# Macaron transformer block: ternary FFN, causal rotary attention, ternary FFN

A Trainium2 kernel in raw Bass, and a series of changes to it. Each change is traced through the code, then its result is given.

Every engine runs its own copy of one unrolled loop over `k`, and helpers such as `proj_unit`, `a_unit`, `b_unit` and `ctx_half` say which unit of work, at which lag, an engine issues in a step. PE projects q and k into `pp`, ACT copies them to t1, and Pool applies the rotary step. DVE takes row maxima from the `pa` banks, and ACT turns the scores in `pb` into `probs`, which holds four places. PE sums `probs` into `psum` and multiplies it with the values into `acc`. ACT, DVE and Pool then build each context half in the single buffer `cf` and split it into `ch` and `cl`; semaphore counts order all of it, across engines and, where needed, within one.

## The inputs

The reference program's inputs, by name, type and shape:

~~~text
L0_attn_x: float32 [2, 1024, 512]
L0_attn_w_q: float32 [512, 512]
L0_attn_w_k: float32 [512, 512]
L0_attn_w_v: float32 [512, 512]
L0_attn_w_o: float32 [512, 512]
L0_ffn_weight: float32 [512, 512]
L0_ffn_bias: float32 [512]
L0_ffn_ln_gamma: float32 [512]
L0_ffn_ln_beta: float32 [512]
~~~

## The kernel

This version passes the check below. Parts that the changes do not touch are left out, as marked.

~~~python
from contextlib import ExitStack
import concourse.bass as bass
from concourse import mybir
F32 = mybir.dt.float32
F16 = mybir.dt.float16
ALU = mybir.AluOpType
ACT = mybir.ActivationFunctionType
AX = mybir.AxisListType
BATCH, T, C, HEADS = 2, 1024, 512, 16
D = C // HEADS
P = 128
TILES = T // P
CC = C // P
HALF = 512
BLOCKS = T // HALF
GH = P // D
GROUPS = HEADS // GH
SETS = 3
LN_EPS = 1e-5
Q_EPS = 1e-5
W_SCALE = 64.0
QK_SCALE = 16.0
CTX_SCALE = 16.0
EXP_SCALE = float(D) ** -0.5 / (QK_SCALE * QK_SCALE)
MAX_SCALE = 2048.0
MASK_ROW = 3 * D
MAX_ROW = MASK_ROW + TILES
ROWS_A = MAX_ROW
ROWS_B = MAX_ROW + 2
STEPS = 48
ALL = BATCH * GROUPS
A_START, B_START = 11, 20
SUM_LAG, PV_LAG = 5, 7
P_PLACES = 4
SLOTS = [(0,), (1,), (2,), (3,), (4, 5), (6,), (7,), (8,), (9,), (10, 11)]
MAX_PLACE = 5
A_ORDER = [(i, half) for i in range(TILES) for half in range(i // 4 + 1)]
A_UNITS = len(A_ORDER)
B_ORDER = [(half, j) for half in range(BLOCKS) for j in range(4 * half + 4)]
B_END = STEPS * (ALL + 1) + B_START + STEPS
LAST_STEP = B_END + PV_LAG + 6
O0_START = STEPS * ALL
O1_START = B_END - 20
CTX_STEPS = [B_START + STEPS * (g + 3) + 10 for g in range(GROUPS)]
def macaron(nc, x, w_q, w_k, w_v, w_o, w_f, bias, gamma, beta, cos_t, sin_t, ident_in, ident16_in,
            q_rows, k_rows, spread, out):
    ctx = ExitStack()
    with ctx:
        def sb(name, shape, dt):
            return ctx.enter_context(nc.sbuf_tensor(name, shape, dt))
        def sem(name):
            return ctx.enter_context(nc.semaphore(name))
        def each(name):
            return [sem(f"{name}{b}") for b in range(BATCH)]
        def dram(name, shape, dt):
            return nc.dram_tensor(name, shape, dt, kind="Internal").ap()
# ... lines 57 to 90 left out
        def flat(tile, n):
            part = tile[:, :, :] if n is None else tile[:, n, :, :]
            return part.rearrange("p h t -> p (h t)").bitcast(F32).rearrange("p (a b) -> p a b", a=4)
        y_big = big[:, 0:4096].rearrange("p (b t c) -> p b t c", b=2, t=4)
        f_big = big[:, 4096:8192].rearrange("p (b c n) -> p b c n", b=BLOCKS, c=CC)
# ... lines 96 to 100 left out
        col_h, col_l = [xh, ch], [xl, cl]
        resid = [[rows[0][:, 4 * bl:4 * bl + 4, :] for bl in range(BLOCKS)], [flat(qst, 0), flat(kst, 0)]]
        stage = [flat(kst, 0), flat(qst, 0), flat(qst, 1), flat(qst, 2)]
        wf_s = flat(cl, None)
        wtg = xl[:, 0:2, :].rearrange("p a t -> p (a t)").rearrange("p (a b) -> p a b", a=4)
        x1_dram = [dram(f"x1_{b}", (P, TILES, C), F32) for b in range(BATCH)]
        xh_dram, xl_dram = dram("xh_1", (P, CC, T), F16), dram("xl_1", (P, CC, T), F16)
        ch_dram, cl_dram = dram("ch_0", (P, GROUPS, T), F16), dram("cl_0", (P, GROUPS, T), F16)
        bank = [ctx.enter_context(nc.psum_tensor(f"bank{i}", [P, HALF], F32)) for i in range(8)]
        pa = bank[0:3]
        pb = bank[3:5]
        acc = bank[5]
        psum = bank[6]
        pp = bank[7]
        pv = [bank[5], bank[6]]
        y1_bank = [bank[0:8], [bank[n % 5] for n in range(8)]]
        f1_bank = [bank[0:4] * 2, bank[3:5] * 4]
        x_bank = [bank[4:8] + bank[0:4], [bank[n % 3] for n in range(8)]]
        y3_bank = [bank[0:2] * 4, [bank[i] for i in (3, 4, 6, 3, 6, 3, 4, 6)]]
        f3_bank = [bank[0:2] * 4, [bank[i] for i in (4, 6, 3, 4, 3, 4, 6, 3)]]
        o_bank = [[bank[7]] * 8, [bank[7], bank[2]] * 2 + [bank[7], bank[5]] * 2]
        s_const = sem("s_const")
        s_tables = sem("s_tables")
        s_bias = sem("s_bias")
        s_brow = sem("s_brow")
        s_w = [sem(f"s_w{i}") for i in range(5)]
        s_rows = [sem(f"s_rows{i}") for i in range(2)]
        s_pool0 = sem("s_pool0")
        s_abs = sem("s_abs")
        s_tot = sem("s_tot")
        s_tern = sem("s_tern")
        s_wh = sem("s_wh")
        s_wl = sem("s_wl")
        s_x = [each(f"s_x{bl}_") for bl in range(BLOCKS)]
        s_link = sem("s_link")
        s_aggr = sem("s_aggr")
        s_var = sem("s_var")
        s_rstd = sem("s_rstd")
        s_y1 = each("s_y1_")
        s_ytr1 = each("s_ytr1_")
        s_f1 = each("s_f1_")
        s_fl1 = each("s_fl1_")
        s_ffn1 = each("s_ffn1_")
        s_up1 = each("s_up1_")
        s_y2 = each("s_y2_")
        s_xtr = each("s_xtr")
        s_xh = each("s_xh")
        s_xl = each("s_xl")
        s_v = each("s_v")
        s_vs = each("s_vs")
# ... lines 151 to 155 left out
        s_up3 = each("s_up3_")
        s_proj = sem("s_proj")
        s_copy = sem("s_copy")
        s_rot = sem("s_rot")
# ... lines 160 to 167 left out
        s_mtr = sem("s_mtr")
        s_mrows = sem("s_mrows")
        s_mdma = [sem(f"s_mdma{i}") for i in range(GH)]
        s_qb = sem("s_qb")
        s_eb = sem("s_eb")
        s_sum = sem("s_sum")
        s_pv = sem("s_pv")
        s_ln = sem("s_ln")
        s_rec = sem("s_rec")
        s_cf = sem("s_cf")
        s_ch = sem("s_ch")
        s_cl = sem("s_cl")
        s_o = each("s_o")
        s_oup = each("s_oup")
        s_x1out = [each(f"s_x1out{bl}_") for bl in range(BLOCKS)]
        s_x1in = each("s_x1in")
        s_xout = sem("s_xout")
        s_xin = [sem(f"s_xin{bl}") for bl in range(BLOCKS)]
        s_cout = [sem(f"s_cout{i}") for i in range(GROUPS)]
        s_cin = [sem(f"s_cin{bl}") for bl in range(BLOCKS)]
        s_out = sem("s_out")
        block = ctx.enter_context(nc.Block())
        def proj_unit(k, lag=0):
            g, r = divmod(k - lag, STEPS)
            if 0 <= g < ALL and r % A_UNITS < len(SLOTS):
                return g, r // A_UNITS, r % A_UNITS
        def proj_after(k, lag):
            u = proj_unit(k, lag)
            return u[:2] if u and u[2] == len(SLOTS) - 1 else None
        def v_unit(k, lag=0):
            n, i = divmod(k - lag, 6)
            if 0 <= n < BATCH * TILES:
                return n // TILES, n % TILES, i
        def o_unit(k, lag=0):
            r, i = divmod(k - lag - O0_START, 12)
            if 0 <= r < TILES and i < 6:
                return 0, r, i
        def o_late(k, lag=0):
            r, i = divmod(k - lag - O1_START, 6)
            if 0 <= r < 4:
                return 1, r, i
        def a_unit(k):
            g, r = divmod(k - A_START, STEPS)
            if 1 <= g <= ALL:
                return g - 1, r // A_UNITS, *A_ORDER[r % A_UNITS]
        def a_bank(u):
            return pa[(u + max(0, (u - MAX_PLACE) // A_UNITS)) % 3]
        def max_bank(n):
            return pa[(A_UNITS * (n + 1) + MAX_PLACE + n) % 3]
        def max_head(k, lag):
            t = a_unit(k - lag)
            return t[:2] if t and t[2:] == A_ORDER[-1] else None
        def b_unit(k):
            g, r = divmod(k - B_START, STEPS)
            if 2 <= g < ALL + 2:
                half, j = B_ORDER[r // GH]
                q0 = max(half * HALF, j * P)
                return g - 2, r // GH, r % GH, half, j, q0, (half + 1) * HALF - q0
        def pv_step(k, lag):
            t = b_unit(k - lag)
            return (t[0], t[1], *t[3:]) if t and t[2] == 0 else None
        def ctx_half(k, lag=1):
            s = pv_step(k - lag, PV_LAG)
            return (s[0], s[2]) if s and s[3] == 4 * s[2] + 3 else None
# ... lines 232 to 235 left out
        X_STEP = [32 + n for n in range(4)] + [44 + n for n in range(4)]
# ... lines 237 to 240 left out
        def product_part(starts, k):
            for r, at in enumerate(starts):
                if at <= k < at + 3:
                    return r, k - at
        @block.sync
        def _(sp):
            def load_x(b, bl):
                sp.dma_start(rows[b][:, 4 * bl:4 * bl + 4, :],
                             x[b, bl * HALF:(bl + 1) * HALF, :].rearrange("(t p) c -> p t c", p=P)).then_inc(s_x[bl][b], 16)
            def load_w(i, w):
                sp.dma_start(stage[i], w.rearrange("(a p) o -> p a o", p=P)).then_inc(s_w[i], 16)
            def mask_rows(first_set, last_set):
                for stack, first, last, const in ((qst, MASK_ROW, MAX_ROW, q_rows), (kst, MASK_ROW, ROWS_B, k_rows)):
                    sp.dma_start(stack[first:last, first_set:last_set, :, :].rearrange("r s h t -> r (s h) t"),
                                 const.rearrange("r (a t) -> r a t", a=1).broadcast_to(
                                     [last - first, (last_set - first_set) * GH, T])).then_inc(s_rows[min(first_set, 1)], 16)
            def residual_out(b, bl):
                sp.wait_ge(s_up1[b], 4 * bl + 4)
                sp.dma_start(x1_dram[b][:, 4 * bl:4 * bl + 4, :], rows[b][:, 4 * bl:4 * bl + 4, :]).then_inc(s_x1out[bl][b], 16)
            def columns_out(bl):
                cols = slice(bl * HALF, (bl + 1) * HALF)
                sp.wait_ge(s_xl[1], 4 * bl + 4)
                sp.dma_start(xh_dram[:, :, cols], ch[:, :, cols]).then_inc(s_xout, 16)
                sp.dma_start(xl_dram[:, :, cols], cl[:, :, cols]).then_inc(s_xout, 16)
            def columns_in(bl):
                cols = slice(bl * HALF, (bl + 1) * HALF)
                sp.wait_ge(s_xout, 64)
                sp.wait_ge(s_proj, 4 * 3 + 2 * bl + 2)
                sp.dma_start(xh[:, :, cols], xh_dram[:, :, cols]).then_inc(s_xin[bl], 16)
                sp.dma_start(xl[:, :, cols], xl_dram[:, :, cols]).then_inc(s_xin[bl], 16)
            def context_out(g):
                sp.wait_ge(s_cl, 2 * g + 2)
                sp.dma_start(ch_dram[:, g, :], ch[:, g, :]).then_inc(s_cout[g], 16)
                sp.dma_start(cl_dram[:, g, :], cl[:, g, :]).then_inc(s_cout[g], 16)
            def context_in(bl):
                cols = slice(bl * HALF, (bl + 1) * HALF)
                for g in range(GROUPS):
                    sp.wait_ge(s_cout[g], 32)
                sp.wait_ge(s_proj, 4 * 7 + 2 * bl + 2)
                sp.dma_start(xh[:, :, cols], ch_dram[:, :, cols]).then_inc(s_cin[bl], 16)
                sp.dma_start(xl[:, :, cols], cl_dram[:, :, cols]).then_inc(s_cin[bl], 16)
            def store(b, r):
                sp.wait_ge(s_up3[b], r + 1)
                sp.dma_start(out[b, r * P:(r + 1) * P, :], resid[b][r // 4][:, r % 4, :]).then_inc(s_out, 16)
# ... lines 285 to 291 left out
            load_w(2, w_v)
            sp.dma_start(cos_s[:, :], cos_t).then_inc(s_tables, 16)
            sp.dma_start(sin_s[:, :], sin_t).then_inc(s_tables, 16)
            load_w(3, w_o)
            sp.wait_ge(s_wl, 2)
# ... lines 297 to 299 left out
            for k in range(LAST_STEP):
                if u := proj_after(k, 11):
                    g, m = u
                    n = 4 * g + m
                    sp.wait_ge(s_rl, n + 1)
                    if n >= 2:
                        g2, m2 = divmod(n - 2, 4)
# ... lines 307 to 320 left out
                if e := max_head(k, 8):
                    g, h = e
                    n = GH * g + h
                    sp.wait_ge(s_mrows, n + 1)
                    sp.dma_start(qst[MAX_ROW:ROWS_B, g % SETS, h, :], mrows[:, n % 2, :]).then_inc(s_mdma[h], 16)
                for bl in range(BLOCKS):
                    if k == F1_STEP[4 * bl + 3] + 6:
# ... lines 328 to 355 left out
            for r in range(TILES):
                store(1, r)
            sp.wait_ge(s_out, 16 * BATCH * TILES)
        @block.gpsimd
        def _(pool):
# ... lines 361 to 365 left out
            def rstd_of(b, bl, i):
                cols = slice(4 * bl, 4 * bl + 4)
                pool.wait_ge(s_var, i)
                pool.tensor_tensor(rstd[:, b, cols], var_e[:, b, cols], half_neg[:, :], ALU.pow).then_inc(s_rstd, 1)
            rstd_of(0, 0, 1)
            rstd_of(0, 1, 2)
            pool.wait_ge(s_bias, 32)
            pool.wait_ge(s_rstd, 2)
            pool.tensor_scalar(bias_rows[0:1, :], cf[0:1, :], -1.0, None, ALU.mult).then_inc(s_brow, 1)
            pool.wait_ge(s_brow, 1)
            pool.tensor_scalar(cf[32:33, :], cf[32:33, :], -1.0, None, ALU.mult).then_inc(s_brow, 1)
            pool.wait_ge(s_brow, 2)
            pool.tensor_copy(bias_rows[32:33, :], cf[32:33, :]).then_inc(s_brow, 1)
            pool.wait_ge(s_brow, 3)
            pool.tensor_tensor(bias_rows[32:33, :], cf[32:33, :], bias_rows[32:33, :], ALU.subtract).then_inc(s_brow, 1)
            pool.wait_ge(s_brow, 4)
            rstd_of(1, 0, 3)
            rstd_of(0, 0, 4)
            rstd_of(1, 1, 5)
            rstd_of(0, 1, 6)
            roots = 6
            lows = 0
            for k in range(LAST_STEP):
                for bl in range(BLOCKS):
                    if k == S2_STEP[bl] + 1:
                        rstd_of(1, bl, 7 + bl)
                        roots = 7 + bl
                    if k == S3_STEP[bl] + 1:
                        rstd_of(0, bl, 9 + bl)
                        roots = 9 + bl
                if u := proj_after(k, 2):
                    n = 4 * u[0] + u[1]
                    cols = slice(u[1] // 2 * HALF, (u[1] // 2 + 1) * HALF)
                    pool.wait_ge(s_copy, n + 1)
                    if n == 0:
                        pool.wait_ge(s_tables, 32)
                    else:
                        pool.wait_ge(s_rl, n)
                    pool.wait_ge(s_rstd, roots)
                    if lows:
                        pool.wait_ge(s_cl, lows)
                    for first in (0, P // 2):
                        other = P // 2 - first
                        pool.tensor_tensor(rot[first:first + P // 2, n % 2, :], t1[other:other + P // 2, n % 2, :],
                                           sin_s[other:other + P // 2, cols], ALU.mult).then_inc(s_rot, 1)
                        pool.wait_ge(s_rot, 3 * n + (2 if first else 1))
                    pool.tensor_tensor(t1[:, n % 2, :], t1[:, n % 2, :], cos_s[:, cols], ALU.mult).then_inc(s_rot, 1)
                    pool.wait_ge(s_rot, 3 * n + 3)
                    pool.tensor_tensor(t1[:, n % 2, :], t1[:, n % 2, :], rot[:, n % 2, :], ALU.add).then_inc(s_rope, 1)
                if u := proj_after(k, 9):
                    n = 4 * u[0] + u[1]
                    pool.wait_ge(s_rh, n + 1)
                    pool.tensor_tensor(rhl[:, n % 2, 1, :], t1[:, n % 2, :], rhl[:, n % 2, 0, :], ALU.subtract
                                       ).then_inc(s_rl, 1)
                if c := ctx_half(k, 5):
                    g, half = c
                    cols = slice(half * HALF, (half + 1) * HALF)
                    pool.wait_ge(s_ch, 2 * g + half + 1)
                    if g == 0:
                        pool.wait_ge(s_xout, 64)
                    if g >= GROUPS:
                        pool.wait_ge(s_cout[g - GROUPS], 32)
                    pool.tensor_tensor(cl[:, g % GROUPS, cols], cf[:, :], ch[:, g % GROUPS, cols], ALU.subtract).then_inc(s_cl, 1)
                    lows = 2 * g + half + 1
            rstd_of(1, 0, 11)
            rstd_of(1, 1, 12)
            pool.wait_ge(s_rstd, 12)
        @block.scalar
        def _(act):
            nc.scalar.preload_act_table_set("natural_log_exp_and_others")
            act.dma_start(ident[:, :], ident_in).then_inc(s_const, 16)
            act.dma_start(gam[:, :], gamma).then_inc(s_const, 16)
            act.dma_start(bet[:, :], beta).then_inc(s_const, 16)
            act.dma_start(ident16[:, :], ident16_in).then_inc(s_const, 16)
            act.dma_start(cf[0:1, :], bias).then_inc(s_bias, 16)
            act.dma_start(cf[32:33, :], bias).then_inc(s_bias, 16)
            def weight_high(i):
                act.wait_ge(s_w[i], 16)
                nc.scalar.activation(wh[:, i, :, :], stage[i], ACT.Copy, scale=W_SCALE).then_inc(s_wh, 1)
            def scale_shift(src, f_high, f_full, done):
                nc.scalar.activation(f_high, src[:, :], ACT.Identity, bias=bet[:, cc:cc + 1], scale=gam[:, cc:cc + 1])
                nc.scalar.activation(f_full, src[:, :], ACT.Identity, bias=bet[:, cc:cc + 1], scale=gam[:, cc:cc + 1]
                                     ).then_inc(done, 1)
            def columns1(b, n):
                nonlocal cc
                bl, cc = divmod(n, CC)
                act.wait_ge(s_ytr1[b], n + 1)
                if b:
                    act.wait_ge(s_fl1[0], n + 1)
                scale_shift(y1_bank[b][n], col_h[b][:, cc, bl * HALF:(bl + 1) * HALF], f1[b][bl][:, cc, :], s_f1[b])
            def columns3(b, n):
                nonlocal cc
                bl, cc = divmod(n, CC)
                act.wait_ge(s_ytr3[b], n + 1)
                if b:
                    act.wait_ge(s_ffn3[0], 4 * bl + 4)
                    act.wait_ge(s_pv, 12 * ALL)
                elif bl:
                    act.wait_ge(s_fl3[0], n - 3)
                scale_shift(y3_bank[b][n], xh[:, cc, bl * HALF:(bl + 1) * HALF], f3[b][bl][:, cc, :], s_f3[b])
            def x_high(b, n):
                bl, c2 = divmod(n, CC)
                act.wait_ge(s_xtr[b], n + 1)
                nc.scalar.activation(col_h[b][:, c2, bl * HALF:(bl + 1) * HALF], x_bank[b][n][:, :], ACT.Copy).then_inc(s_xh[b], 1)
            cc = 0
            weight_high(0)
# ... lines 472 to 479 left out
            for k in range(LAST_STEP):
# ... lines 481 to 490 left out
                if (v := v_unit(k, 1)) and v[2] == 5:
                    b, r, i = v
                    act.wait_ge(s_v[b], r + 1)
                    act.wait_ge(s_x1out[r // 4][b], 16)
                    nc.scalar.activation(rows[b][:, r, :], pv[r % 2][:, :], ACT.Copy, scale=1.0 / W_SCALE).then_inc(s_vs[b], 1)
                if u := proj_after(k, 1):
                    n = 4 * u[0] + u[1]
                    act.wait_ge(s_proj, n + 1)
                    if n >= 2:
                        act.wait_ge(s_rl, n - 1)
                    nc.scalar.activation(t1[:, n % 2, :], pp[:, :], ACT.Copy).then_inc(s_copy, 1)
                if t := b_unit(k):
                    g, st, h, half, j, q0, n = t
                    u = STEPS * g + GH * st + h
                    act.wait_ge(s_qb, u + 1)
                    if 12 * g + st >= P_PLACES:
                        act.wait_ge(s_pv, 12 * g + st + 1 - P_PLACES)
                    nc.scalar.activation(probs[:, st % P_PLACES, h, 0:n], pb[u % 2][:, 0:n], ACT.Exp,
                                         scale=EXP_SCALE).then_inc(s_eb, 1)
                if e := max_head(k, 7):
                    n = GH * e[0] + e[1]
                    act.wait_ge(s_mtr, n + 1)
                    if n >= 2:
                        g2, h2 = divmod(n - 2, GH)
                        act.wait_ge(s_mdma[h2], (g2 + 1) * 16)
                    nc.scalar.activation(mrows[:, n % 2, :], max_bank(n)[0:2 * TILES, 0:P // 2].bitcast(F16), ACT.Copy).then_inc(s_mrows, 1)
                if u := proj_after(k, 8):
                    n = 4 * u[0] + u[1]
                    act.wait_ge(s_rope, n + 1)
                    if n >= 2:
                        act.wait_ge(s_spread[n % 2], (n // 2) * 32)
                    nc.scalar.activation(rhl[:, n % 2, 0, :], t1[:, n % 2, :], ACT.Copy).then_inc(s_rh, 1)
                if c := ctx_half(k, 0):
                    n = 2 * c[0] + c[1]
                    act.wait_ge(s_sum, 12 * c[0] + 4 + 8 * c[1])
                    if n:
                        act.wait_ge(s_cl, n)
                    nc.scalar.activation(cf[:, :], psum[:, :], ACT.Ln).then_inc(s_ln, 1)
                    act.wait_ge(s_ln, n + 1)
                    nc.scalar.activation(cf[:, :], cf[:, :], ACT.Exp, scale=-1.0).then_inc(s_rec, 1)
                if c := ctx_half(k, 4):
                    g, half = c
                    act.wait_ge(s_cf, 2 * g + half + 1)
                    if g == 0:
                        act.wait_ge(s_xout, 64)
                    if g >= GROUPS:
                        act.wait_ge(s_cout[g - GROUPS], 32)
                    nc.scalar.activation(ch[:, g % GROUPS, half * HALF:(half + 1) * HALF], cf[:, :], ACT.Copy).then_inc(s_ch, 1)
            for n in range(8):
                columns3(1, n)
        @block.vector
        def _(dve):
            links = [0]
            def link(ins):
                links[0] += 1
                ins.then_inc(s_link, 1)
                dve.wait_ge(s_link, links[0])
            def statistics(b, bl, n, mul, add, src):
                for r in range(4):
                    last = nc.vector.bn_stats(stats[:, 4 * bl + r, :], src[:, r, :])
                    last = last.then_inc(s_link, 1)
                    links[0] += 1
                dve.wait_ge(s_link, links[0])
                nc.vector.memset(hold[:, n - 1:n], 0.0)
                for r in range(4 * bl, 4 * bl + 4):
                    nc.vector.bn_aggr(mv[:, b, r, :], stats[:, r, :]).then_inc(s_aggr, 1)
                dve.wait_ge(s_aggr, 4 * n)
                cols = slice(4 * bl, 4 * bl + 4)
                nc.vector.tensor_scalar(var_e[:, b, cols], mv[:, b, cols, 1], mul, add, ALU.mult, ALU.add).then_inc(s_var, 1)
            def normalize(b, bl, n, src, dst, done):
                dve.wait_ge(s_rstd, n)
                for r in range(4):
                    at = 4 * bl + r
                    nc.vector.tensor_scalar(dst[:, r, :], src[:, r, :], mv[:, b, at, 0:1], rstd[:, b, at:at + 1],
                                            ALU.subtract, ALU.mult).then_inc(done, 1)
            def f_low(n, f_full, f_high, f_lo, ready, done):
                bl, cc = divmod(n, CC)
                cols = slice(bl * HALF, (bl + 1) * HALF)
                dve.wait_ge(ready, n + 1)
                nc.vector.tensor_tensor(f_lo[:, cc, cols], f_full[bl][:, cc, :], f_high[:, cc, cols], ALU.subtract
                                        ).then_inc(done, 1)
            def ffn_update(r, banks, res, ready, done):
                dve.wait_ge(ready, r + 1)
                nc.vector.scalar_tensor_tensor(res[r // 4][:, r % 4, :], banks[r][:, :], -0.5, res[r // 4][:, r % 4, :],
                                               ALU.mult, ALU.add).then_inc(done, 1)
            def x_low(b, n):
                bl, cc = divmod(n, CC)
                dve.wait_ge(s_xh[b], n + 1)
                cols = slice(bl * HALF, (bl + 1) * HALF)
                nc.vector.tensor_tensor(col_l[b][:, cc, cols], x_bank[b][n][:, :], col_h[b][:, cc, cols], ALU.subtract
                                        ).then_inc(s_xl[b], 1)
            def attention_update(b, r):
                dve.wait_ge(s_o[b], r + 1)
                dve.wait_ge(s_x1in[b], 32)
                at = resid[b][r // 4][:, r % 4, :]
                nc.vector.scalar_tensor_tensor(at, o_bank[b][r][:, :], 1.0 / (CTX_SCALE * W_SCALE), at, ALU.mult, ALU.add
                                               ).then_inc(s_oup[b], 1)
            def weight_scale():
                dve.wait_ge(s_w[4], 16)
                nc.vector.tensor_reduce(sums[:, 0:1], wf_s, AX.XY, ALU.add, apply_absolute_value=True).then_inc(s_abs, 1)
            def ternary():
                dve.wait_ge(s_tot, 1)
                nc.vector.tensor_scalar(sums[:, 1:2], pp[:, 0:1], 1.0 / (C * C), Q_EPS, ALU.mult, ALU.add).then_inc(s_abs, 1)
                dve.wait_ge(s_abs, 2)
                nc.vector.tensor_scalar(sums[:, 2:3], sums[:, 1:2], 0.5, None, ALU.mult).then_inc(s_abs, 1)
                nc.vector.tensor_scalar(sums[:, 3:4], sums[:, 1:2], -0.5, None, ALU.mult).then_inc(s_abs, 1)
                dve.wait_ge(s_abs, 4)
                nc.vector.tensor_scalar(wtg, wf_s, sums[:, 2:3], None, ALU.is_gt).then_inc(s_abs, 1)
                dve.wait_ge(s_abs, 5)
                nc.vector.scalar_tensor_tensor(wt[:, :, :], wf_s, sums[:, 3:4], wtg, ALU.is_lt, ALU.subtract).then_inc(s_tern, 1)
            def weight_low(i, cc):
                dve.wait_ge(s_wh, i + 1)
                last = nc.vector.scalar_tensor_tensor(wl[:, i, cc, :], stage[i][:, cc, :], W_SCALE, wh[:, i, cc, :],
                                                      ALU.mult, ALU.subtract)
                if cc == CC - 1:
                    last.then_inc(s_wl, 1)
            TWICE = (1 + LN_EPS, LN_EPS * LN_EPS)
            ONCE = (1.0, LN_EPS)
# ... lines 609 to 641 left out
            for k in range(LAST_STEP):
# ... lines 643 to 663 left out
                        dve.wait_ge(s_ytr1[1], 4 * bl + 4)
                        normalize(1, bl, 7 + bl, blocks[1][bl], y1[1][bl], s_y2[1])
                    if k == S3_STEP[bl]:
                        dve.wait_ge(s_oup[0], 4 * bl + 4)
                        statistics(0, bl, 9 + bl, *TWICE, resid[0][bl])
                    if k == N3_STEP[bl]:
                        if bl:
                            dve.wait_ge(s_ytr3[0], 4)
                        normalize(0, bl, 9 + bl, resid[0][bl], y3[0][bl], s_y3[0])
                if t := a_unit(k):
                    g, h, i, half = t
                    u = k - A_START - STEPS
                    at = A_UNITS * (GH * (g % GROUPS) + h) + i + 4 * half
                    dve.wait_ge(s_qa, u + 1)
                    n = min(HALF, (i + 1) * P - half * HALF)
                    nc.vector.tensor_reduce(rmax[:, at:at + 1], a_bank(u)[:, 0:n], AX.X, ALU.max,
                                            negate=True).then_inc(s_max, 1)
                if (o := o_unit(k, 1) or o_late(k, 1)) and o[2] == 5:
                    attention_update(o[0], o[1])
                if e := max_head(k, 1):
                    n = GH * e[0] + e[1]
                    s, at = n % 2, A_UNITS * (n % HEADS)
                    dve.wait_ge(s_max, A_UNITS * (n + 1))
                    if n >= 2:
                        dve.wait_ge(s_mtr, n - 1)
                    link(nc.vector.tensor_tensor(rmax[:, at + 4:at + 8], rmax[:, at + 4:at + 8],
                                                 rmax[:, at + 8:at + 12], ALU.min))
                    link(nc.vector.tensor_scalar(mparts[:, s, 0, :], rmax[:, at:at + 8], 1.0 / MAX_SCALE, None, ALU.mult))
                    nc.vector.scalar_tensor_tensor(mparts[:, s, 1, :], rmax[:, at:at + 8], 1.0 / MAX_SCALE,
                                                   mparts[:, s, 0, :], ALU.mult, ALU.subtract).then_inc(s_mp, 1)
                if c := ctx_half(k, 2):
                    n = 2 * c[0] + c[1]
                    dve.wait_ge(s_rec, n + 1)
                    dve.wait_ge(s_pv, 12 * c[0] + 4 + 8 * c[1])
                    nc.vector.scalar_tensor_tensor(cf[:, :], acc[:, :], CTX_SCALE, cf[:, :], ALU.mult, ALU.mult).then_inc(s_cf, 1)
            dve.wait_ge(s_oup[1], 4)
            statistics(1, 0, 11, *TWICE, resid[1][0])
            normalize(1, 0, 11, resid[1][0], y3[1][0], s_y3[1])
            attention_update(1, 4)
            attention_update(1, 5)
            attention_update(1, 6)
            for n in range(4):
                f_low(n, f3[1], xh, xl, s_f3[1], s_fl3[1])
            attention_update(1, 7)
            dve.wait_ge(s_oup[1], 8)
            statistics(1, 1, 12, *TWICE, resid[1][1])
# ... lines 710 to 717 left out
        def _(pe):
            pe.wait_ge(s_pool0, 1)
            pe.wait_ge(s_abs, 1)
            nc.tensor.matmul(pp[:, 0:1], ones[:, :], sums[:, 0:1], start=True, stop=True).then_inc(s_tot, 1)
            pe.wait_ge(s_const, 16 * 4)
            def transposed(dst, src, cc, done):
                for r in range(4):
                    last = nc.tensor.transpose(dst[:, r * P:(r + 1) * P], src[:, r, cc * P:(cc + 1) * P], ident[:, :])
                last.then_inc(done, 1)
            def product(dst, r, high, low, parts, done):
                for n in parts:
                    if n == 0:
                        last = nc.tensor.matmul(dst[:, :], ones16[:, :], bias_rows[:, :], start=True, stop=False)
                    else:
                        a, cc = divmod(n - 1, CC)
                        last = nc.tensor.matmul(dst[:, :], (high, low)[a][:, cc, r * P:(r + 1) * P], wt[:, cc, :],
                                                start=False, stop=(n == 2 * CC))
                if parts[-1] == 2 * CC:
                    last.then_inc(done, 1)
            def output_products(b, r, ns):
                high, low = ((xh, xl), (ch, cl))[b]
                for n in ns:
                    a, g = divmod(n, GROUPS)
                    last = nc.tensor.matmul(o_bank[b][r][:, :], (high, low)[PASSES[a][0]][:, g, r * P:(r + 1) * P],
                                            (wh, wl)[PASSES[a][1]][:, 3, g, :], start=(n == 0), stop=(n == 3 * GROUPS - 1))
                if ns[-1] == 3 * GROUPS - 1:
                    last.then_inc(s_o[b], 1)
            PASSES = [(0, 0), (1, 0), (0, 1)]
            THIRDS = [(0, 1, 2), (3, 4, 5), (6, 7, 8)]
# ... lines 747 to 762 left out
            for k in range(LAST_STEP):
# ... lines 764 to 783 left out
                if t := a_unit(k):
# ... lines 785 to 793 left out
                    if heads > 0 and turn == 2:
                        pe.wait_ge(s_mrows, heads)
                    elif heads > 0 and turn < 2:
                        pe.wait_ge(s_max, u - 1)
# ... lines 798 to 803 left out
                if u := proj_unit(k):
# ... lines 805 to 820 left out
                    if i == len(SLOTS) - 1:
                        last.then_inc(s_proj, 1)
                        evacuated += 1
                if o := o_unit(k):
# ... lines 825 to 832 left out
                if o := o_late(k):
                    b, r, i = o
                    if i == 0 and r == 0:
                        pe.wait_ge(s_mrows, GH * ALL)
                        pe.wait_ge(s_max, STEPS * ALL)
                        pe.wait_ge(s_cl, 2 * ALL - 1)
                        pe.wait_ge(s_oup[0], TILES)
                    if i == 0 and r >= 2:
                        pe.wait_ge(s_oup[1], r - 1)
                    output_products(1, r, (2 * i, 2 * i + 1))
                if v := v_unit(k):
                    b, r, i = v
                    if i == 0:
# ... lines 846 to 849 left out
                        elif b:
                            pe.wait_ge(s_vs[0], TILES - 1 + r)
                    for n in (2 * i, 2 * i + 1):
                        a, cc = divmod(n, CC)
# ... lines 854 to 856 left out
                    if i == 5:
                        last.then_inc(s_v[b], 1)
                for n in range(8):
                    if k == Y1_STEP[n]:
# ... lines 861 to 872 left out
                    if k == Y3_STEP[n]:
                        pe.wait_ge(s_y3[0], 4 * (n // 4) + 4)
                        pe.wait_ge(s_max, STEPS * ALL)
                        pe.wait_ge(s_mrows, GH * ALL)
                        if n in (2, 3, 6, 7):
                            pe.wait_ge(s_f3[0], n - 1)
# ... lines 879 to 896 left out
                if t := pv_step(k, SUM_LAG):
                    g, st, half, j, q0, n = t
                    pe.wait_ge(s_eb, STEPS * g + GH * (st + 1))
                    if st == 0 and g % GROUPS == 0:
                        pe.wait_ge(s_vs[g // GROUPS], TILES)
                    if j == 0 and (g or half):
                        pe.wait_ge(s_ln, 2 * g + half)
                    if g == 0 and st == 0:
                        pe.wait_ge(s_vs[1], TILES)
                    for h in range(GH):
                        last = nc.tensor.matmul(psum[h * D:(h + 1) * D, q0 - half * HALF:HALF], ones[:, 0:D],
                                                probs[:, st % P_PLACES, h, 0:n], start=(j == 0), stop=(j == 4 * half + 3),
                                                skip_group_check=True)
                    last.then_inc(s_sum, 1)
                if t := pv_step(k, PV_LAG):
                    g, st, half, j, q0, n = t
                    if j == 0 and (g or half):
                        pe.wait_ge(s_cf, 2 * g + half)
                    og = g % GROUPS
                    for h in range(GH):
                        last = nc.tensor.matmul(acc[h * D:(h + 1) * D, q0 - half * HALF:HALF],
                                                rows[g // GROUPS][:, j, (GH * og + h) * D:(GH * og + h + 1) * D],
                                                probs[:, st % P_PLACES, h, 0:n], start=(j == 0), stop=(j == 4 * half + 3),
                                                skip_group_check=True)
                    last.then_inc(s_pv, 1)
            for r in range(TILES):
                if F3_STEP[r] + 3 > LAST_STEP:
# ... lines 924 to 953 left out
_INS = ["L0_attn_x", "L0_attn_w_q", "L0_attn_w_k", "L0_attn_w_v", "L0_attn_w_o", "L0_ffn_weight",
# ... lines 955 to 972 left out
def _by_halves(w):
    return w.reshape(GROUPS, GH, 2, D // 2, C).transpose(0, 2, 3, 1, 4).reshape(C, C)
def kernel(**inputs):
# ... lines 976 to 986 left out
    for name, a in named:
        arrays[f"in_{name}_dram"] = a
        args.append(nc.dram_tensor(f"in_{name}_dram", a.shape, _mybir.dt.from_np(a.dtype), kind="ExternalInput").ap())
    out = nc.dram_tensor("out_0_dram", (BATCH, T, C), F32, kind="ExternalOutput").ap()
    spread = nc.dram_tensor("spread", (2, 3, P, HALF), F16, kind="Internal").ap()
# ... lines 992 to 995 left out
~~~

## The check

Each version is built for the chip and then run in the instruction-level simulator with its race detector on. The run must end, and the outputs must be finite and agree with the reference within bounds. A version can fail by a data race (a PSUM bank conflict among them), a semaphore race, a deadlock, NaN or inf, wrong values, a read of memory that it has not written, or a refusal by the build. The simulator fills memory that was never written with NaN and refuses most reads of bytes that still belong to an earlier tile.

## Change 1, to the kernel above

~~~diff
--- before.py
+++ after.py
@@ -30,7 +30,7 @@
 STEPS = 48
 ALL = BATCH * GROUPS
 A_START, B_START = 11, 20
-SUM_LAG, PV_LAG = 5, 7
+SUM_LAG, PV_LAG = 5, 9
 P_PLACES = 4
 SLOTS = [(0,), (1,), (2,), (3,), (4, 5), (6,), (7,), (8,), (9,), (10, 11)]
 MAX_PLACE = 5
@@ -417,7 +417,7 @@
                     pool.wait_ge(s_rh, n + 1)
                     pool.tensor_tensor(rhl[:, n % 2, 1, :], t1[:, n % 2, :], rhl[:, n % 2, 0, :], ALU.subtract
                                        ).then_inc(s_rl, 1)
-                if c := ctx_half(k, 5):
+                if c := ctx_half(k, 4):
                     g, half = c
                     cols = slice(half * HALF, (half + 1) * HALF)
                     pool.wait_ge(s_ch, 2 * g + half + 1)
@@ -426,7 +426,6 @@
                     if g >= GROUPS:
                         pool.wait_ge(s_cout[g - GROUPS], 32)
                     pool.tensor_tensor(cl[:, g % GROUPS, cols], cf[:, :], ch[:, g % GROUPS, cols], ALU.subtract).then_inc(s_cl, 1)
-                    lows = 2 * g + half + 1
             rstd_of(1, 0, 11)
             rstd_of(1, 1, 12)
             pool.wait_ge(s_rstd, 12)
@@ -520,7 +519,7 @@
                     if n >= 2:
                         act.wait_ge(s_spread[n % 2], (n // 2) * 32)
                     nc.scalar.activation(rhl[:, n % 2, 0, :], t1[:, n % 2, :], ACT.Copy).then_inc(s_rh, 1)
-                if c := ctx_half(k, 0):
+                if c := ctx_half(k, -3):
                     n = 2 * c[0] + c[1]
                     act.wait_ge(s_sum, 12 * c[0] + 4 + 8 * c[1])
                     if n:
@@ -528,7 +527,7 @@
                     nc.scalar.activation(cf[:, :], psum[:, :], ACT.Ln).then_inc(s_ln, 1)
                     act.wait_ge(s_ln, n + 1)
                     nc.scalar.activation(cf[:, :], cf[:, :], ACT.Exp, scale=-1.0).then_inc(s_rec, 1)
-                if c := ctx_half(k, 4):
+                if c := ctx_half(k, 3):
                     g, half = c
                     act.wait_ge(s_cf, 2 * g + half + 1)
                     if g == 0:
@@ -691,7 +690,7 @@
                     link(nc.vector.tensor_scalar(mparts[:, s, 0, :], rmax[:, at:at + 8], 1.0 / MAX_SCALE, None, ALU.mult))
                     nc.vector.scalar_tensor_tensor(mparts[:, s, 1, :], rmax[:, at:at + 8], 1.0 / MAX_SCALE,
                                                    mparts[:, s, 0, :], ALU.mult, ALU.subtract).then_inc(s_mp, 1)
-                if c := ctx_half(k, 2):
+                if c := ctx_half(k, 1):
                     n = 2 * c[0] + c[1]
                     dve.wait_ge(s_rec, n + 1)
                     dve.wait_ge(s_pv, 12 * c[0] + 4 + 8 * c[1])
~~~

The change raises PV_LAG to 9, moves the context-half Ln, cf multiply, ch copy and cl subtract to other lags, and stops updating `lows`. Two things are to be checked: whether Pool's rope instructions need no wait on s_cl behind the cl subtract, and whether the Ln's waits on s_sum and s_cl can be met at its new place before it overwrites cf.

`lows` starts at 0 and the deleted line alone raised it, so `if lows:` is never true and rope issues no wait on s_cl. With PV_LAG 9 the first cl subtract (g 0, half 0) stands at step 141, the next rope, n = 11, at step 143. That rope waits for s_copy at 12, s_rl at 11 and s_rstd. The subtract behind s_rl 11 stands at step 138, ahead of the cl subtract, and ACT first waits on s_cl at step 166.

The cl subtract covers 128 partitions, so core 4 reads 64-79 of cf and ch. The first rot multiply writes rot[0:64] from t1[64:128], so core 0 reads partitions 64-79. By the Trainium skill's page GPSIMD Engine Reference, a core starts the next instruction once its own share is done. Two cores may thus read the same 16 partitions at once, unordered: a data race.

The Ln is in order. At step 134 it needs s_sum 4, from PE's step 133; at step 166 it needs s_cl 1, from the subtract of step 141.

Verdict: it fails with a data race.

Result: the version failed with a data race.

~~~text
RaceCondition: Serialization hazard (Pool instruction with Q7 core 4 reading SBUF partitions 64-79 then Pool instruction with Q7 core 0 reading SBUF partitions 64-79): the earlier instruction is Pool instruction #77 and engine Pool is only synchronized with Pool instructions through #76 when the current instruction issues; two Q7 cores both reading, or both writing, the same 16 SBUF partitions at the same time can corrupt data and hang the Pool engine (seen on trn2 hardware). Make the Pool engine wait for the earlier instruction's completion before it issues the current one.
Earlier instruction:
I-602 :  PL TensorTensor wait:S[s_xout]>=64 out=[dt.float16@cl_set:[[4096, 128], [1, 512]]] in=[dt.float32@cf_set:[[512, 128], [1, 512]], dt.float16@ch_set:[[4096, 128], [1, 512]]] op=AluOpType.subtract  update:S[s_cl]++1
Current instruction:
[cut]
~~~

## Change 2, to the kernel above

~~~diff
--- before.py
+++ after.py
@@ -507,14 +507,14 @@
                         act.wait_ge(s_pv, 12 * g + st + 1 - P_PLACES)
                     nc.scalar.activation(probs[:, st % P_PLACES, h, 0:n], pb[u % 2][:, 0:n], ACT.Exp,
                                          scale=EXP_SCALE).then_inc(s_eb, 1)
-                if e := max_head(k, 7):
+                if e := max_head(k, 6):
                     n = GH * e[0] + e[1]
                     act.wait_ge(s_mtr, n + 1)
                     if n >= 2:
                         g2, h2 = divmod(n - 2, GH)
                         act.wait_ge(s_mdma[h2], (g2 + 1) * 16)
-                    nc.scalar.activation(mrows[:, n % 2, :], max_bank(n)[0:2 * TILES, 0:P // 2].bitcast(F16), ACT.Copy).then_inc(s_mrows, 1)
-                if u := proj_after(k, 8):
+                    nc.scalar.activation(mrows[:, n % 2, :], pp[0:2 * TILES, 0:P // 2].bitcast(F16), ACT.Copy).then_inc(s_mrows, 1)
+                if u := proj_after(k, 6):
                     n = 4 * u[0] + u[1]
                     act.wait_ge(s_rope, n + 1)
                     if n >= 2:
@@ -676,8 +676,25 @@
                     at = A_UNITS * (GH * (g % GROUPS) + h) + i + 4 * half
                     dve.wait_ge(s_qa, u + 1)
                     n = min(HALF, (i + 1) * P - half * HALF)
-                    nc.vector.tensor_reduce(rmax[:, at:at + 1], a_bank(u)[:, 0:n], AX.X, ALU.max,
+                    nc.vector.tensor_reduce(rmax[:, at:at + 1], pa[u % 3][:, 0:n], AX.X, ALU.max,
                                             negate=True).then_inc(s_max, 1)
+                if u := proj_after(k, 1):
+                    n = 4 * u[0] + u[1]
+                    cols = slice(u[1] // 2 * HALF, (u[1] // 2 + 1) * HALF)
+                    dve.wait_ge(s_proj, n + 1)
+                    if n == 0:
+                        dve.wait_ge(s_tables, 32)
+                    if n >= 2:
+                        dve.wait_ge(s_rl, n - 1)
+                    nc.vector.tensor_tensor(t1[:, n % 2, :], pp[:, :], cos_s[:, cols], ALU.mult)
+                for lag, first in ((1, 0), (2, P // 2)):
+                    if u := proj_after(k, lag):
+                        n, other = 4 * u[0] + u[1], P // 2 - first
+                        cols = slice(u[1] // 2 * HALF, (u[1] // 2 + 1) * HALF)
+                        last = nc.vector.tensor_tensor(rot[first:first + P // 2, n % 2, :], pp[other:other + P // 2, :],
+                                                       sin_s[other:other + P // 2, cols], ALU.mult)
+                        if first:
+                            last.then_inc(s_rot, 1)
                 if (o := o_unit(k, 1) or o_late(k, 1)) and o[2] == 5:
                     attention_update(o[0], o[1])
                 if e := max_head(k, 1):
~~~

The change makes DVE write t1 and rot from pp, has ACT read maxima from pp, changes two ACT lags, and reads pa[u % 3] in the maximum. Two things are to be checked: whether the mrows copy and tensor_reduce read the banks PE writes for them, and whether the writes of t1 and rot by ACT, DVE and Pool are ordered, with s_rot counts that fit.

The mrows copy read `max_bank(n)`, one of the pa banks, and now reads pp, which is bank 7. `a_bank(u)` shifts by (u - 5) // 12, so at u = 17 it names pa[0] while `pa[u % 3]` is pa[2]. The diff touches no PE line, so both reads leave the banks those helpers name. Both first matter at step 76.

At step 10, for n = 0, ACT still issues `nc.scalar.activation(t1[:, n % 2, :], pp[:, :], ACT.Copy)` once s_proj is 1. DVE's new multiply reads all of pp and writes the same t1 place. It waits for s_proj at 1 and s_tables at 32; no printed line makes it wait on s_copy. Neither wait puts it behind ACT's copy, so both engines may read bank 7 over 128 partitions at once. The Trainium skill's page PSUM — Partial Sum Buffer counts a ScalarE read beside a VectorE read of one bank and quadrant as a collision.

s_rot is also wrong: DVE adds a fourth increment per n, from step 11, while Pool's waits count three. The unordered pair on bank 7 comes before it.

Verdict: it fails with a data race.

Result: the version failed with a data race.

~~~text
PsumBankConflict: PSUM bank conflict (core 0): DVE READ(bank7) and the earlier Activation READ(bank7) both use PSUM bank 7, partitions 0-31, and nothing orders them: the earlier instruction is Activation instruction #50 and engine DVE is only synchronized with Activation instructions through #47. Two engines may not access one 2048-byte PSUM bank within the same 32-partition quadrant at the same time, reads included and whether or not their bytes overlap (here partitions 0-127 on Activation and 0-127 on DVE): the bank is one single-ported RAM per partition and the hardware does not arbitrate. On trn2 the NEFF runs to completion and NRT reports TRAINIUM_NC_ERROR_TYPE_PSUM_COLLISION (NRT_EXEC_COMPLETED_WITH_ERR, code 1004), a colliding read can return corrupted data and a colliding Activation or DVE write is mostly dropped; measured for every pairing of a PE write, an Activation read or write and a DVE read or write in one block, clean across quadrants and across banks. Order the two with a semaphore wait, or put them on different banks. (neuron-cc's scheduler fences such pairs, in a pass concourse does not run; Tile serializes the accesses to each PSUM bank.)
[cut]
~~~

## Change 3, to the kernel above

This one passes the check and is taken as given; a later change starts from it.

~~~diff
--- before.py
+++ after.py
@@ -30,7 +30,7 @@
 STEPS = 48
 ALL = BATCH * GROUPS
 A_START, B_START = 11, 20
-SUM_LAG, PV_LAG = 5, 7
+SUM_LAG, PV_LAG = 5, 9
 P_PLACES = 4
 SLOTS = [(0,), (1,), (2,), (3,), (4, 5), (6,), (7,), (8,), (9,), (10, 11)]
 MAX_PLACE = 5
@@ -417,7 +417,7 @@
                     pool.wait_ge(s_rh, n + 1)
                     pool.tensor_tensor(rhl[:, n % 2, 1, :], t1[:, n % 2, :], rhl[:, n % 2, 0, :], ALU.subtract
                                        ).then_inc(s_rl, 1)
-                if c := ctx_half(k, 5):
+                if c := ctx_half(k, 4):
                     g, half = c
                     cols = slice(half * HALF, (half + 1) * HALF)
                     pool.wait_ge(s_ch, 2 * g + half + 1)
@@ -528,7 +528,7 @@
                     nc.scalar.activation(cf[:, :], psum[:, :], ACT.Ln).then_inc(s_ln, 1)
                     act.wait_ge(s_ln, n + 1)
                     nc.scalar.activation(cf[:, :], cf[:, :], ACT.Exp, scale=-1.0).then_inc(s_rec, 1)
-                if c := ctx_half(k, 4):
+                if c := ctx_half(k, 3):
                     g, half = c
                     act.wait_ge(s_cf, 2 * g + half + 1)
                     if g == 0:
@@ -691,7 +691,7 @@
                     link(nc.vector.tensor_scalar(mparts[:, s, 0, :], rmax[:, at:at + 8], 1.0 / MAX_SCALE, None, ALU.mult))
                     nc.vector.scalar_tensor_tensor(mparts[:, s, 1, :], rmax[:, at:at + 8], 1.0 / MAX_SCALE,
                                                    mparts[:, s, 0, :], ALU.mult, ALU.subtract).then_inc(s_mp, 1)
-                if c := ctx_half(k, 2):
+                if c := ctx_half(k, 1):
                     n = 2 * c[0] + c[1]
                     dve.wait_ge(s_rec, n + 1)
                     dve.wait_ge(s_pv, 12 * c[0] + 4 + 8 * c[1])
~~~

## Change 4, on top of change 3

~~~diff
--- before.py
+++ after.py
@@ -520,7 +520,7 @@
                     if n >= 2:
                         act.wait_ge(s_spread[n % 2], (n // 2) * 32)
                     nc.scalar.activation(rhl[:, n % 2, 0, :], t1[:, n % 2, :], ACT.Copy).then_inc(s_rh, 1)
-                if c := ctx_half(k, 0):
+                if c := ctx_half(k, -3):
                     n = 2 * c[0] + c[1]
                     act.wait_ge(s_sum, 12 * c[0] + 4 + 8 * c[1])
                     if n:
~~~

The change moves ACT's Ln and reciprocal Exp for each context half three steps earlier, from ctx_half lag 0 to -3. Two things are to be checked: whether PE can bring s_sum to the awaited count without needing anything ACT issues after that Ln, and whether the wait on s_cl keeps cf intact until the previous half's ch copy and cl subtract have read it.

Let B be the step of group g's first Exp, 20 + 48(g + 2). With PV_LAG 9 and lag -3 the Ln stands at B+18 for half 0 and B+50 for half 1, and waits for s_sum at 12g+4 and 12g+12. PE's sum blocks for st 3 and st 11 stand at B+17 and B+49. They wait for s_eb at 48g+16 and 48g+48, the Exps of steps up to B+15 and B+47, which precede the Ln in ACT's queue. PE's s_ln and s_cf waits on the way concern earlier halves only, so the count is reached without ACT work behind the Ln.

The previous half's cf is read by the ch copy and the cl subtract. Each subtract adds one to s_cl and itself waits on s_ch, so `act.wait_ge(s_cl, n)` covers both readers of half n-1. The copies stand at B+24 and B+56 and the subtracts at B+25 and B+57, while the following Lns stand at B+50 and B+66. ACT therefore never waits for a copy queued behind its own Ln, and cf stays whole until read.

Verdict: it passes the check.

Result: the version passed the check.

## Change 5, to the kernel above

~~~diff
--- before.py
+++ after.py
@@ -30,7 +30,7 @@
 STEPS = 48
 ALL = BATCH * GROUPS
 A_START, B_START = 11, 20
-SUM_LAG, PV_LAG = 5, 7
+SUM_LAG, PV_LAG = 5, 9
 P_PLACES = 4
 SLOTS = [(0,), (1,), (2,), (3,), (4, 5), (6,), (7,), (8,), (9,), (10, 11)]
 MAX_PLACE = 5
@@ -520,7 +520,7 @@
                     if n >= 2:
                         act.wait_ge(s_spread[n % 2], (n // 2) * 32)
                     nc.scalar.activation(rhl[:, n % 2, 0, :], t1[:, n % 2, :], ACT.Copy).then_inc(s_rh, 1)
-                if c := ctx_half(k, 0):
+                if c := ctx_half(k, -3):
                     n = 2 * c[0] + c[1]
                     act.wait_ge(s_sum, 12 * c[0] + 4 + 8 * c[1])
                     if n:
~~~

The change raises PV_LAG to 9 and moves ACT's Ln and reciprocal Exp to ctx_half lag -3, leaving the other context lags alone. Two things are to be checked: whether the Ln's wait on s_sum can be met by sum matmuls PE reaches without later ACT work, and whether PE's waits on s_cf and s_cl are met with the cf multiply and cl subtract two steps later.

Let B be 20 + 48(g + 2), the step of group g's first Exp. The Ln now stands at B+18 and B+50. Its count, 12g+4 or 12g+12, comes from PE's sum blocks at B+17 and B+49. Those wait for s_eb at 48g+16 and 48g+48, met by Exps of steps up to B+15 and B+47, ahead of the Ln in ACT's queue. The `j == 0` blocks wait for s_ln of earlier halves. The Ln's own wait on s_cl asks for the subtracts of B+10 and B+26, which have read cf behind the ch copies of B+9 and B+25, also ahead of the Ln in ACT's queue, so no circle runs through this Ln.

The value block with j 0 waits on s_cf: at B+25 for half 1 and at B+57 for the next group. The multiplies stand at DVE steps B+23 and B+55. They need s_rec, from the Exp beside the Ln, and s_pv from value blocks at B+21 and B+53, which PE has already issued.

`pe.wait_ge(s_cl, 2 * ALL - 1)` asks for 15 at step 480. The fifteenth subtract is g 7, half 0, with B = 452: value block at 473, multiply at 475, ch copy at 477, subtract at 478. PE's share lies before its wait, and both counts arrive.

Verdict: it passes the check.

Result: the version passed the check.
